# A change to a kernel

A Trainium2 kernel in raw Bass. Each change is traced through the code before it is run; then its result is given, and at the end why.

## The inputs

From the reference program:

~~~python
kernel_name = 'mk_prb_d1_jaxref_r4_4902b3'
_drawn_inputs = setup_inputs
def setup_inputs(seed: int=0):
    np.random.seed(seed)
    _w = jnp.asarray
    def _L0_attn_setup():
        import jax, jax.numpy as jnp
        import numpy as np
        DIM = 256
        H = 16
        HD = DIM // H // 2
        LAMBDA_INIT = 0.8 - 0.6 * float(np.exp(-0.3 * 0))
        EPS = 1e-05
        def _rms_norm(x, w, eps):
            return x * jax.lax.rsqrt(jnp.mean(jnp.square(x), axis=-1, keepdims=True) + eps) * w
        key = jax.random.key(seed)
        ks = jax.random.split(key, 9)
        B, N = (4, 1024)
        return {'x': jax.random.normal(ks[0], (B, N, DIM), jnp.float32), 'w_qkv': jax.random.normal(ks[1], (3 * DIM, DIM), jnp.float32) * 0.02, 'w_proj': jax.random.normal(ks[2], (DIM, DIM), jnp.float32) * 0.02, 'b_proj': jnp.zeros((DIM,), jnp.float32), 'lambda_q1': jax.random.normal(ks[3], (HD,), jnp.float32) * 0.1, 'lambda_k1': jax.random.normal(ks[4], (HD,), jnp.float32) * 0.1, 'lambda_q2': jax.random.normal(ks[5], (HD,), jnp.float32) * 0.1, 'lambda_k2': jax.random.normal(ks[6], (HD,), jnp.float32) * 0.1, 'sub_norm_w': jnp.ones((2 * HD,), jnp.float32)}
    _L0_attn_in = _L0_attn_setup()
    def _L0_ffn_setup():
        import jax, jax.numpy as jnp
        import numpy as np
        B, S, D, E, F = (4, 512, 256, 8, 1024)
        key = jax.random.key(seed)
        k0, k1, k2, k3 = jax.random.split(key, 4)
        x = jax.random.normal(k0, (B, S, D), dtype=jnp.float32)
        wg = jax.random.normal(k1, (D, E), dtype=jnp.float32) * 0.02
        w_gate = jax.random.normal(k2, (E, D, F), dtype=jnp.float32) * 0.02
        w_down = jax.random.normal(k3, (E, F, D), dtype=jnp.float32) * 0.02
        return {'x': x, 'wg': wg, 'w_gate': w_gate, 'w_down': w_down}
    _L0_ffn_in = _L0_ffn_setup()
    _d = {'L0_attn_x': _L0_attn_in['x'], 'L0_attn_w_qkv': _L0_attn_in['w_qkv'], 'L0_attn_w_proj': _L0_attn_in['w_proj'], 'L0_attn_b_proj': _L0_attn_in['b_proj'], 'L0_attn_lambda_q1': _L0_attn_in['lambda_q1'], 'L0_attn_lambda_k1': _L0_attn_in['lambda_k1'], 'L0_attn_lambda_q2': _L0_attn_in['lambda_q2'], 'L0_attn_lambda_k2': _L0_attn_in['lambda_k2'], 'L0_attn_sub_norm_w': _L0_attn_in['sub_norm_w'], 'L0_ffn_wg': _L0_ffn_in['wg'], 'L0_ffn_w_gate': _L0_ffn_in['w_gate'], 'L0_ffn_w_down': _L0_ffn_in['w_down']}
    _x0 = _d['L0_attn_x']
    _d['L0_attn_x'] = jax.random.normal(jax.random.fold_in(jax.random.key(seed), 1), (4, 1024, 256), dtype=_x0.dtype)
    del _x0
    return _d
def setup_inputs(seed=0):
    import zlib
    import numpy as np
    out = dict(_drawn_inputs(seed))
    spreads = {'L0_attn_b_proj': (0.0, 0.1), 'L0_attn_sub_norm_w': (1.0, 0.2)}
    factors = {'L0_attn_lambda_q1': 64.0,
     'L0_attn_lambda_k1': 64.0,
     'L0_attn_lambda_q2': 8.0,
     'L0_attn_lambda_k2': 8.0}
    for name, (base, spread) in spreads.items():
        noise = np.random.default_rng([zlib.crc32(name.encode()), seed]).standard_normal(out[name].shape)
        drawn = base * np.exp(spread * noise) if base else spread * noise
        out[name] = jnp.asarray(drawn.astype(out[name].dtype))
    for name, factor in factors.items():
        out[name] = (out[name] * factor).astype(out[name].dtype)
    return out
~~~

## The kernel

This version passes the check below. Parts that the changes do not touch are left out, as marked.

~~~python
from contextlib import ExitStack
import numpy as np
import concourse.bass as bass
from concourse import mybir
P = 128
F32 = mybir.dt.float32
F32R = mybir.dt.float32r
BF16 = mybir.dt.bfloat16
I32 = mybir.dt.int32
ALU = mybir.AluOpType
ACT = mybir.ActivationFunctionType
AX = mybir.AxisListType
B, N, D = 4, 1024, 256
H, HD = 16, 8
VW = 2 * HD
T = B * N
NT = T // P
TB = N // P
KC = D // P
E, F = 8, 1024
C = 2 * T // E
FC = F // P
G = B * H
NTERM = 6
STACK = NTERM * HD
NEG = 2
SLOTS = 4
PSLOTS = 8
PV_FIRST, PV_LAST = 9, 37
TURN_AT = 5
INVERT_AT = 7
# ... lines 32 to 37 stand in the diff
STEPS = 2 * KG
NO_MAXIMUM_AT = (1, 5, 6, 12, 16, 21, 25, 30)
HALVES = STEPS - len(NO_MAXIMUM_AT)
VP = VW + 1
QUAD = 32
LAMBDA_INIT = 0.8 - 0.6 * float(np.exp(-0.3 * 0))
EPS = 1e-5
SCALE = float(HD) ** -0.5
# ... lines 46 to 54 left out
NPART = 3
PARTS = 3
TILES = E * C // P
GROUP = 8
BETWEEN = 18
# ... lines 60 to 62 left out
HIGH_AT = (10, 11)
GATES_AT, GELU_AT = 12, 13
HEAD_AT = 5
FIRST_CODE = 134 * 2 ** 7
TO_INTEGER = 3.0 * 2.0 ** 22
RUNS = ((0, 3, 0), (3, 2, 1), (5, 1, 2))
HEAD_DMAS = 2 * 2 * len(RUNS)
# ... lines 70 to 75 stand in the diff
        def sb(name, shape, dt):
            return ctx.enter_context(nc.sbuf_tensor(name, shape, dt))
        def sem(name):
            return ctx.enter_context(nc.semaphore(name))
        q_stack = nc.dram_tensor("q_stack", (NPART, G, 2, HD, N), BF16, kind="Internal").ap()
        k_stack = nc.dram_tensor("k_stack", (NPART, G, 2, HD, N), BF16, kind="Internal").ap()
        full_stack = nc.dram_tensor("full_stack", (G, FULL, 2, N), BF16, kind="Internal").ap()
        v_heads = nc.dram_tensor("v_heads", (G, P, TB, VP), F32, kind="Internal").ap()
        token_rows = nc.dram_tensor("token_rows", (T, D), F32, kind="Internal").ap()
        expert_rows = nc.dram_tensor("expert_rows", (E * C, D), F32, kind="Internal").ap()
        SLAB_X, SLAB_T, SLAB_V, SLAB_R = NT * D, KC * T, 2 * W_PART + 2 * H * TB * VP, 3 * 4 * CH
        slab_at = -(-nc.sbuf_base // 32) * 32
        sb("slab", [P, SLAB_X + SLAB_T + SLAB_V + SLAB_R], F32)
        def at(name, columns, first):
            return nc.alloc_sbuf_tensor_at(name, [P, columns], F32, offset=slab_at + 4 * first)
        def rounded_at(name, columns, first):
            return nc.alloc_sbuf_tensor_at(name, [P, columns], F32R, offset=slab_at + 4 * first)
        arena_x = at("arena_x", SLAB_X, 0)
        arena_t = at("arena_t", SLAB_T, SLAB_X)
        arena_v = at("arena_v", SLAB_V, SLAB_X + SLAB_T)
        arena_r = at("arena_r", SLAB_R, SLAB_X + SLAB_T + SLAB_V)
        arena_q = sb("arena_q", [P, 5 * N], F32)
        qk_ring = sb("qk_ring", [P, MAX_SLOTS, 2, N], BF16)
        later_slots = arena_q[:, :].bitcast(BF16).rearrange("p (k i n) -> p k i n", k=5, i=2)
        v_ring = sb("v_ring", [P, SLOTS, 2, TB, VP], F32)
        slabs_r = arena_r[:, :].rearrange("p (a n) -> p a n", a=3)
        xn = arena_x[:, :].rearrange("p (t d) -> p t d", t=NT)
        acc = xn
# ... lines 104 to 107 left out
        V_STAGE = H * TB * VP
        v_stage = [slab[:, first:first + V_STAGE].rearrange("p (h t w) -> p h t w", h=H, t=TB)
                   for slab, first in ((arena_v, 2 * W_PART), (arena_v, 2 * W_PART + V_STAGE), (arena_r, 4 * CH))]
        w_ring = [arena[:, 0:4 * W_PART].rearrange("p (w i n) -> p w i n", w=2, i=2) for arena in (arena_v, arena_x)]
        w_parts = [rounded_at(f"w_parts{s}", 4 * W_PART, first)[:, :].rearrange("p (w i n) -> p w i n", w=2, i=2)
                   for s, first in ((0, SLAB_X + SLAB_T), (1, 0))]
        gate_parts = [w_parts[s][:, 0].rearrange("p i (k f) -> p i k f", k=KC) for s in range(2)]
        down_parts = [w_parts[s][:, 1].rearrange("p i (f d) -> p i f d", f=FC) for s in range(2)]
        att = arena_v[:, 0:G * TB * VW].rearrange("p (t g w) -> p t g w", t=TB, g=G)
        att_rows = arena_v[:, 0:G * TB * VW].rearrange("p (t n) -> p t n", t=TB)
        parts = arena_q[:, 0:PARTS * 3 * N // 2].bitcast(BF16).rearrange("p (s c n) -> p s c n", s=PARTS, c=3)
        rest = sb("rest", [P, 2, N], F32)
        w_qk = sb("w_qk", [P, KC, 2 * D], F32)
        max_qk = [qk_ring[:, k] for k in range(MAX_SLOTS)]
        score_qk = [later_slots[:, k] for k in range(SCORE_SLOTS)]
        w_v_router = sb("w_v_router", [P, KC, D + E], F32)
# ... lines 124 to 126 left out
        lam_in = sb("lam_in", [P, 4, HD], F32)
        lam_prod = sb("lam_prod", [P, 2, HD], F32)
# ... lines 129 to 134 left out
        before = sb("before", [P, P], BF16)
        ones_bf = sb("ones_bf", [P, N], BF16)
# ... lines 137 to 141 left out
        logits = sb("logits", [P, NT, E], F32)
        lg_work = sb("lg_work", [P, NT, E], F32)
        lg_rest = sb("lg_rest", [P, NT, E], F32)
        expert_m8 = sb("expert_m8", [P, E], F32)
# ... lines 146 to 148 left out
        mask = sb("mask", [P, 2, NT, E], F32)
        mask_bf = sb("mask_bf", [P, 2, NT, E], BF16)
        earlier = sb("earlier", [P, 2, NT + 1, E], BF16)
# ... lines 152 to 157 left out
        slot = sb("slot", [P, 2, NT], F32)
# ... lines 159 to 172 left out
        row_half = sb("row_half", [P, 2, 2, 2 * TB], F32)
        row_neg = sb("row_neg", [P, 2, 2 * TB], F32)
        neg_parts = sb("neg_parts", [P, 2, 2, NEG, TB], BF16)
        neg_blocks = sb("neg_blocks", [P, 2, QUAD], BF16)
        neg_halves = neg_parts[:].rearrange("p k s a t -> p k (s a t)").rearrange("p k (a u) -> p k a u", a=NEG)
        o_turned_sb = sb("o_turned_sb", [P, 2, TB, QUAD], F32)
        inv_sum = sb("inv_sum", [P, 2, TB], F32)
        o_scaled = sb("o_scaled", [P, 2, TB, VW], F32)
        o_head = sb("o_head", [P, TB, VW], F32)
        o_square = sb("o_square", [P, TB, VW], F32)
        gathered = sb("gathered", [P, 2, 2, D], F32)
        sq_sum = sb("sq_sum", [P, G * TB], F32)
# ... lines 185 to 253 left out
        max_in = [sem(f"max_in{i}") for i in range(MAX_SLOTS)]
        score_in = [sem(f"score_in{i}") for i in range(SCORE_SLOTS)]
        v_in = [sem(f"v_in{i}") for i in range(SLOTS)]
        ones_set = sem("ones_set")
        neg_in = [sem(f"neg_in{i}") for i in range(MAX_SLOTS)]
        full_out = [sem(f"full_out{i}") for i in range(MAX_SLOTS)]
# ... lines 260 to 266 left out
        st_psum = sem("st_psum")
        exp_done = sem("exp_done")
        pv_done = sem("pv_done")
        o_cleared = sem("o_cleared")
        o_turned = sem("o_turned")
        inv_ready = sem("inv_ready")
        lam_applied = sem("lam_applied")
        scaled_ready = sem("scaled_ready")
# ... lines 275 to 281 stand in the diff
        xb_ready = sem("xb_ready")
        estimated = sem("estimated")
        root_step = sem("root_step")
        normed = sem("normed")
        ot_psum = sem("ot_psum")
        ot_copied = sem("ot_copied")
        ot_ready = sem("ot_ready")
# ... lines 289 to 292 left out
        x_tiles = x.rearrange("b (t p) d -> p (b t) d", p=P)
        out_tiles = out.rearrange("b (t p) d -> p (b t) d", p=P)
        N_SMALL = 4
        ROOT_HEADS = ((0, H), (H, 2 * H), (2 * H, 3 * H), (3 * H, G - 4), (G - 4, G))
# ... lines 297 to 301 left out
        LN_CHUNK = 8
        LATE_HALVES = 2 * (2 * TB * G - EARLY)
        halves_before = [min(LATE_HALVES, HALVES * (step // STEPS) + step % STEPS - sum(k < step % STEPS for k in NO_MAXIMUM_AT))
                         for step in range(STEPS * G + 1)]
        join_steps = [next(step for step in range(STEPS * G + 1) if halves_before[step] >= 2 * 2 * TB * (h + 1 - EARLY_HEADS))
                      for h in range(G)]
        def pv_step(kg):
            return PV_FIRST + kg * (PV_LAST - PV_FIRST) // (KG - 1)
        def half_at(g, i):
            step = STEPS * g + i
# ... lines 312 to 315 left out
        def neg_turn_step(h):
            return join_step(h) + (30 if h < G - 4 else 16)
        def invert_step(g):
            return STEPS * (g + 1) + INVERT_AT
        def join_chunk(h):
            return (2 * TB * h + 2 * TB - 1) // BETWEEN + 1
        def store_step(h):
            return neg_turn_step(h) // STEPS + 1
        def score_load_step(h):
            return max(h - SCORE_SLOTS + 1, store_step(h) if h in late_heads else 0)
# ... lines 326 to 332 stand in the diff
            return 2 * ((n + 1) % 3)
        def rows_bank(n):
            return ROWS_BANK if n > 0 else FIRST_ROWS_BANK
        late_heads = range(next(h for h in range(G) if join_chunk(h) >= 2 * E), G)
        def from_first(eng, s, value):
            if not isinstance(value, int) or value > 0:
                eng.wait_ge(s, value)
        def root_columns(k):
            return slice(TB * ROOT_HEADS[k][0], TB * ROOT_HEADS[k][1])
# ... lines 342 to 345 left out
        def half_of(n):
            g, j = divmod(n, STEPS)
# ... lines 348 to 356 left out
        def _(sp):
            w_columns = w_qkv_t.rearrange("(k p) n -> p k n", p=P)
            sp.dma_start(w_v_router[:, :, D:D + E], wg.rearrange("(k p) e -> p k e", p=P)).then_inc(w_v_in, 16)
            for i in range(NT // LN_CHUNK):
                tiles = slice(LN_CHUNK * i, LN_CHUNK * (i + 1))
                if i >= 2:
                    sp.wait_ge(x_in[i - 2], 16)
                sp.dma_start(xn[:, tiles, :], x_tiles[:, tiles, :]).then_inc(x_in[i], 16)
# ... lines 365 to 373 left out
            def store_rows(b):
                sp.wait_ge(xn_ready, TB * (b + 1))
                sp.dma_start(token_rows[b * N:(b + 1) * N, :].rearrange("(t p) d -> p t d", p=P),
                             xn[:, b * TB:(b + 1) * TB, :]).then_inc(xn_out, 16)
            def store_v(b):
                sp.wait_ge(v_copied, TB * (b + 1))
                sp.dma_start(v_heads[b * H:(b + 1) * H].rearrange("h p t w -> p h (t w)"),
                             v_stage[b % 3].rearrange("p h t w -> p h (t w)")).then_inc(v_out[b % 3], 16)
            for b in range(B - 1):
                store_rows(b)
            store_v(0)
            store_rows(B - 1)
# ... lines 386 to 419 stand in the diff
                if g < EARLY_HEADS:
                    for s in range(2):
                        rows = max_qk[k][HALF * s + STACK:HALF * s + SROWS, 0, :].rearrange("r (t b i) -> r t b i", b=P // QUAD, i=QUAD)
                        for b in range(P // QUAD):
                            first = QUAD * b + NEG * TB * s
                            sp.dma_start(rows[:, :, b, :], neg_blocks[first:first + NEG * TB, g % 2, :]).then_inc(neg_in[k], 16)
                else:
                    for b in range(P // QUAD):
# ... lines 428 to 437 stand in the diff
                return rows[bass.ds(n * CH, CH), :].rearrange("(t p) d -> p t d", p=P)
            for b in range(B):
                for m in range(4):
                    n = 4 * b + m
                    stack = q_stack if m < 2 else k_stack
                    g0 = b * H + (m % 2) * (H // 2)
                    sp.wait_ge(parts_ready, n + 1)
                    sp.dma_start(stack[:, g0:g0 + H // 2].rearrange("j g s d n -> (g s d) j n"), parts[:, n % PARTS]).then_inc(parts_out[n % PARTS], 16)
                    if n == 2:
                        sp.wait_ge(v_out[0], 32)
                        for s in (1, 2):
                            sp.wait_ge(v_out[s], 16)
                        load_down(0, 0)
                    if n == HEAD_AT:
                        sp.wait_ge(ones_set, 1)
# ... lines 453 to 459 stand in the diff
            load_gate(1, 1)
            load_down(1, 1)
            def expert_step(n):
                e, s = n // 2, n % 2
                if n + 1 < MAX_SLOTS:
                    load_for_max(n + 1)
                for h in range(late_heads.start):
                    if join_chunk(h) + 1 == n:
# ... lines 468 to 476 stand in the diff
                sp.wait_ge(down_copied, 4 * n + 4)
                sp.dma_start(chunk(expert_rows, n), rows_out[:, s]).then_inc(rows_stored[s], 16)
                if s == 1 and e + 2 < E:
                    sp.wait_ge(down_psum, 4 * n + 4)
                    load_gate(e + 2, e % 2)
# ... lines 482 to 510 stand in the diff
                sp.wait_ge(y_ready, t + OUT_TILES)
                sp.dma_start(out_tiles[:, t:t + OUT_TILES, :], acc[:, t:t + OUT_TILES, :]).then_inc(stored, 16)
            sp.wait_ge(stored, 16 * NT // OUT_TILES)
        @block.gpsimd
        def _(pool):
            nc.gpsimd.memset(zeros, 0.0).then_inc(consts, 1)
            nc.gpsimd.memset(ones_bf[:], 1.0).then_inc(consts, 1)
# ... lines 518 to 524 left out
            nc.gpsimd.iota(expert_m8[:], pattern=[[1, E]], base=-E, channel_multiplier=0,
# ... lines 526 to 535 left out
            for k in range(MAX_SLOTS):
                nc.gpsimd.memset(max_qk[k], 1.0).then_inc(ones_set, 1)
# ... lines 538 to 545 left out
            pool.wait_ge(xn_out, 16 * B)
# ... lines 547 to 553 left out
            for s in range(PARTS):
                pool.wait_ge(parts_out[s], stored_by(4 * B - 1, s))
            pool.wait_ge(qk_psum, 4 * B)
            def scale_heads(g):
                pool.wait_ge(inv_ready, g + 1)
                nc.gpsimd.tensor_tensor(inv_sum[:], inv_sum[:], half_factor[:].unsqueeze(2).broadcast_to([P, 2, TB]),
                                        ALU.mult).then_inc(lam_applied, 1)
                pool.wait_ge(lam_applied, g + 1)
                nc.gpsimd.tensor_tensor(o_scaled[:], o_turned_sb[:, :, :, 0:VW],
                                        inv_sum[:].unsqueeze(3).broadcast_to([P, 2, TB, VW]), ALU.mult).then_inc(scaled_ready, 1)
# ... lines 564 to 568 left out
            def square_sums(g):
# ... lines 570 to 574 left out
                w, n = VW // 2, 1
                while w > 1:
                    pool.wait_ge(sq_step, 4 * g + n)
                    nc.gpsimd.tensor_tensor(o_square[:, :, 0:w], o_square[:, :, 0:w], o_square[:, :, w:2 * w],
                                            ALU.add).then_inc(sq_step, 1)
                    w, n = w // 2, n + 1
                pool.wait_ge(sq_step, 4 * g + n)
# ... lines 582 to 589 stand in the diff
                    for s in range(2):
                        pool.wait_ge(rows_stored[s], 16 * E)
                if t >= 2:
                    pool.wait_ge(acc_ready, 2 * (t - 1))
                nc.gpsimd.indirect_dma_start(
                    out=gathered[:, t % 2, c, :], out_offset=None, in_=expert_rows,
                    in_offset=bass.IndirectOffsetOnAxis(ap=slot_i[:, c, t:t + 1], axis=0)).then_inc(gather_in[t % 2], 16)
            def combine(u):
# ... lines 598 to 601 left out
                for c in range(2):
# ... lines 603 to 607 left out
                    nc.gpsimd.tensor_tensor(acc[:, u, :], acc[:, u, :], gathered[:, u % 2, c, :],
# ... lines 609 to 624 left out
            def normalize_heads(k):
                first, last = ROOT_HEADS[k]
                heads = att[:, :, first:last, :]
                factors = inv_rms[:, root_columns(k)].rearrange("p (h t) -> p t h", h=last - first)
                pool.wait_ge(root_step, ROOT_STEPS * (k + 1))
                nc.gpsimd.tensor_tensor(heads, heads, factors.unsqueeze(3).broadcast_to([P, TB, last - first, VW]),
# ... lines 631 to 636 left out
            def neg_split(g):
                whole, one = row_neg[:, g % 2, :], ones_bf[:, 0:2 * TB]
# ... lines 639 to 657 left out
            for n in range(2 * E):
                hidden_low(n, 0)
                hidden_low(n, 1)
                for h in range(late_heads.start):
                    if join_chunk(h) == n:
# ... lines 663 to 665 left out
                if n // 2 + 1 < E:
                    next_weights_low(n)
                if n + 2 < 2 * E:
                    find_rows(n + 2)
            for g in range(G):
                for h in late_heads:
                    if (g == 0 or invert_step(g - 1) < join_step(h)) and join_step(h) <= invert_step(g):
                        neg_split(h)
                if g + 1 in ROOT_AT:
                    refine_root(ROOT_AT.index(g + 1))
                    normalize_heads(ROOT_AT.index(g + 1))
# ... lines 677 to 690 left out
        def _(act):
            def deviation(i):
                tiles = slice(LN_CHUNK * i, LN_CHUNK * (i + 1))
                act.wait_ge(var_ready, i + 1)
                nc.scalar.activation(std[:, tiles], mean_var[:, tiles, 1], ACT.Sqrt).then_inc(std_ready, 1)
            def copy_v(n):
                act.wait_ge(v_psum, n + 1)
                b, t = n // TB, n % TB
# ... lines 699 to 701 left out
                nc.scalar.copy(logits[:, n, :], banks[:, 4 + n % 4, D:D + E]).then_inc(v_copied, 1)
# ... lines 703 to 729 left out
            def first_weights_high(which, loaded):
                act.wait_ge(loaded[0], 16)
# ... lines 732 to 734 left out
            for n in range(4 * B):
# ... lines 736 to 738 left out
                if n + 1 < 4 * B:
# ... lines 740 to 752 left out
            def next_weights_high(n):
                s, which = 1 - n // 2 % 2, n % 2
                loaded = gate_in if which == 0 else down_in
                act.wait_ge(loaded[s], 16 * (n // 4) + 16 * (1 + n // 2 % 2))
                nc.scalar.copy(w_parts[s][:, which, HI], w_ring[s][:, which, LO]).then_inc(w_high, 1)
            for n in range(2 * E):
                for f in range(FC):
# ... lines 760 to 763 left out
                    if n == 0 and f == 1:
                        middle(4 * B - 1)
                if n // 2 + 1 < E:
                    next_weights_high(n)
                if n + 1 < 2 * E:
# ... lines 769 to 771 left out
            def attention_step(g):
                for i in range(STEPS):
                    kg, qh = divmod(i, 2)
                    if qh == 0 and KG * g + kg >= PSLOTS:
                        act.wait_ge(pv_done, KG * g + kg - PSLOTS + 1)
                    act.wait_ge(st_psum, STEPS * g + i + 1)
                    nc.scalar.activation(probs[:, kg % PSLOTS, qh, :], banks[:, st_bank(STEPS * g + i), :],
                                         ACT.Exp).then_inc(exp_done, 1)
            for g in range(G):
                attention_step(g)
# ... lines 782 to 787 left out
        def _(dve):
# ... lines 789 to 793 left out
            def mean_variance(i):
                dve.wait_ge(x_in[i], 16)
                tiles = range(LN_CHUNK * i, LN_CHUNK * (i + 1))
                for t in tiles:
                    last = nc.vector.bn_stats(stats[:, t, :], xn[:, t, :])
                link(last)
                for t in tiles:
                    last = nc.vector.bn_aggr(mean_var[:, t, :], stats[:, t, :])
                link(last)
                var = mean_var[:, LN_CHUNK * i:LN_CHUNK * (i + 1), 1]
                nc.vector.tensor_scalar(var, var, EPS, None, ALU.add).then_inc(var_ready, 1)
            def normalize(i):
                tiles = slice(LN_CHUNK * i, LN_CHUNK * (i + 1))
                dve.wait_ge(std_ready, i + 1)
                link(nc.vector.reciprocal(rstd[:, tiles], std[:, tiles]))
# ... lines 809 to 823 left out
            def over_experts(ap, tiles):
                return ap.unsqueeze(2).broadcast_to([P, tiles, E])
            m8 = expert_m8[:].unsqueeze(1).broadcast_to([P, GROUP, E])
            def choose(c, lg, tiles):
                work = lg_work[:, tiles, :]
                link(nc.vector.tensor_reduce(top[:, c, tiles], lg, AX.X, ALU.max))
                link(nc.vector.tensor_tensor(work, lg, over_experts(top[:, c, tiles], GROUP), ALU.is_equal))
                link(nc.vector.tensor_tensor(work, work, m8, ALU.mult))
                link(nc.vector.tensor_reduce(choice_m8[:, c, tiles], work, AX.X, ALU.min))
                link(nc.vector.tensor_tensor(mask[:, c, tiles, :], m8, over_experts(choice_m8[:, c, tiles], GROUP), ALU.is_equal))
            for i in range(NT // GROUP):
                tiles = slice(GROUP * i, GROUP * (i + 1))
                dve.wait_ge(v_copied, GROUP * (i + 1))
                choose(0, logits[:, tiles, :], tiles)
                link(nc.vector.scalar_tensor_tensor(out=lg_rest[:, tiles, :], in0=mask[:, 0, tiles, :], scalar=-3.0e38,
                                                    in1=logits[:, tiles, :], op0=ALU.mult, op1=ALU.add))
                choose(1, lg_rest[:, tiles, :], tiles)
                link(nc.vector.tensor_copy(mask_bf[:, :, tiles, :], mask[:, :, tiles, :]))
                for t in range(GROUP * i, GROUP * (i + 1)):
                    last = nc.vector.tensor_tensor(earlier[:, :, t + 1, :], earlier[:, :, t, :], mask_bf[:, :, t, :], ALU.add)
                    if t + 1 < NT:
                        link(last)
            last.then_inc(mask_ready, 1)
# ... lines 847 to 858 left out
            def find_slots():
# ... lines 860 to 864 left out
                link(nc.vector.tensor_scalar(slot[:], choice_m8[:], float(E), float(C), ALU.add, ALU.mult))
                link(nc.vector.tensor_tensor(slot[:], slot[:], loc[:], ALU.add))
                nc.vector.tensor_copy(slot_i[:], slot[:])
                link(nc.vector.tensor_scalar(slot_tile[:], slot[:], 0.5 - P / 2, 1.0 / P, ALU.add, ALU.mult))
                link(nc.vector.tensor_scalar(slot_tile[:], slot_tile[:], TO_INTEGER, None, ALU.add))
                link(nc.vector.tensor_scalar(slot_tile[:], slot_tile[:], TO_INTEGER, None, ALU.subtract))
                nc.vector.scalar_tensor_tensor(out=low_bf[:], in0=slot_tile[:], scalar=-float(P), in1=slot[:],
# ... lines 872 to 874 left out
            def over(ap, rows):
                return ap[:].rearrange("p c t -> p (c t)").unsqueeze(1).broadcast_to([P, rows, 2 * NT])
            HALF_S, QUARTER = TILES // 2, P // 4
            def tile_is(h):
                rows = slice(h * HALF_S, (h + 1) * HALF_S)
                nc.vector.tensor_tensor(tile_side[:, rows, :], numbers[:, rows.start + 1:rows.stop + 1, :], over(tile_bf, HALF_S),
                                        ALU.is_equal).then_inc(sides_ready, 1)
            def tile_tokens(h):
                rows = slice(h * HALF_S, (h + 1) * HALF_S)
                dve.wait_ge(code_step, 6)
                dve.wait_ge(sides_ready, 6)
                nc.vector.tensor_tensor(tile_side[:, rows, :], tile_side[:, rows, :], over(token_code, HALF_S),
                                        ALU.mult).then_inc(sides_ready, 1)
            def low_is(q):
                rows = slice(q * QUARTER, (q + 1) * QUARTER)
                nc.vector.tensor_tensor(low_side[:, rows, :], numbers[:, rows, :], over(low_bf, QUARTER),
# ... lines 891 to 905 left out
            for n in range(4 * B):
# ... lines 907 to 923 left out
                if n + 1 < 4 * B:
# ... lines 925 to 943 left out
            def smax(m):
                g, j = divmod(m, 2 * TB)
# ... lines 946 to 951 left out
            def half_max(n):
                g, u, h = half_of(n)
                dve.wait_ge(half_psum, n + 1)
                if n % STEPS == 0:
# ... lines 956 to 958 left out
            def neg_join(g):
                if g < EARLY_HEADS:
                    dve.wait_ge(smax_done, 2 * TB * (g + 1))
                else:
                    dve.wait_ge(half_done, STEPS * (g + 1 - EARLY_HEADS))
# ... lines 964 to 967 left out
            def neg_turn(g):
                dve.wait_ge(neg_ready, 2 * g + 2)
                if g >= 2:
                    dve.wait_ge(neg_in[(g - 2) % MAX_SLOTS], neg_landed(g - 2))
# ... lines 972 to 977 left out
            def expert_step(n):
                e, s = n // 2, n % 2
                first = BETWEEN * n
                for h in range(late_heads.start):
                    if join_chunk(h) == n:
                        neg_join(h)
                for j in range(3):
                    smax(first + j)
                if n == 0:
                    split_low(4 * B - 1)
                for j in range(3, 6):
                    smax(first + j)
                for h in range(late_heads.start):
                    if join_chunk(h) == n:
                        neg_turn(h)
                for j in range(6, 12):
                    smax(first + j)
                if n + 1 < 2 * E:
# ... lines 996 to 999 left out
                for j in range(12, 15):
                    smax(first + j)
                down_sum(n, 1)
                down_sum(n, 2)
                for j in range(15, 18):
                    smax(first + j)
# ... lines 1006 to 1008 left out
            for n in range(2 * E):
                expert_step(n)
            dve.wait_ge(down_copied, 8 * E)
            nc.vector.memset(o_columns(), 0.0).then_inc(o_cleared, 1)
            def o_turn(g):
                dve.wait_ge(pv_done, KG * (g + 1))
                from_first(dve, scaled_ready, g)
# ... lines 1016 to 1026 left out
            def add_projected(t):
                dve.wait_ge(acc_ready, 2 * t + 2)
                dve.wait_ge(y_psum, t + 1)
                nc.vector.tensor_tensor(acc[:, t, :], banks[:, Y_BANKS[t % 3], 0:D], acc[:, t, :], ALU.add).then_inc(y_ready, 1)
            def attention_step(g):
                for i in range(STEPS):
                    for h in late_heads:
                        if join_step(h) == STEPS * g + i:
                            neg_join(h)
                    n = half_at(g, i)
                    if n is not None:
                        half_max(n)
                    if i == TURN_AT and g > 0:
                        o_turn(g - 1)
                    if i == INVERT_AT and g > 0:
                        o_invert(g - 1)
                    if g in ROOT_AT and i == 8:
                        estimate_root(ROOT_AT.index(g))
                    for h in late_heads:
                        if neg_turn_step(h) == STEPS * g + i:
                            neg_turn(h)
            for g in range(G):
                attention_step(g)
# ... lines 1050 to 1053 left out
            for t in range(NT + LEAD):
                if t == 0:
                    o_turn(G - 1)
                if t < NT:
                    tile_low(t)
                if t == 0:
                    o_invert(G - 1)
# ... lines 1061 to 1065 left out
        def _(pe):
            pe.wait_ge(consts, 4)
            def v_and_logits(quad):
                for n in range(4 * quad, 4 * quad + 4):
                    if n >= 4:
                        pe.wait_ge(v_copied, n - 3)
                    for c in range(KC):
                        mm = pe.matmul(banks[:, 4 + n % 4, 0:D + E], xn_t[:, c, n * P:(n + 1) * P], w_v_router[:, c, :],
# ... lines 1074 to 1090 left out
            def count_earlier():
# ... lines 1092 to 1095 left out
                pe.matmul(counts[:, NT * E:2 * NT * E], ones_bf[:, 0:P], earlier[:, 0, NT, :].unsqueeze(1).broadcast_to([P, NT, E]),
# ... lines 1097 to 1103 left out
            def turn_rows(n):
                s = n % 2
                pe.wait_ge(rows_in_s[s], 64 * (n // 2 + 1))
                from_first(pe, rows_t_ready, 2 * n)
# ... lines 1108 to 1111 left out
            def qk_tokens(b, c, half):
                return xn_t[:, c, b * N + half * CH:b * N + (half + 1) * CH]
            def q_tokens(b, c, half):
                return xn_t[:, c, b * N:(b + 1) * N].rearrange("p (t q i) -> p q t i", t=TB, q=P // QUAD)[:, 2 * half:2 * half + 2]
            pe.wait_ge(w_qk_in, 16)
            for n in range(4 * B):
# ... lines 1118 to 1122 left out
                for half in range(2):
                    for c in range(KC):
                        mm = pe.matmul(banks[:, qk_bank(n) + half, :], w_qk[:, c, m * P:(m + 1) * P],
                                       qk_tokens(b, c, half) if m >= 2 else q_tokens(b, c, half),
# ... lines 1127 to 1134 left out
            def expert_smax(n, j):
                m = BETWEEN * n + j
                g = m // (2 * TB)
                if m % (2 * TB) == 0:
                    pe.wait_ge(max_in[g % MAX_SLOTS], HEAD_DMAS * 16 * (g // MAX_SLOTS + 1))
                if j == 2:
                    from_first(pe, down_copied, 4 * n)
                elif j == 12:
                    pe.wait_ge(gelu_done, FC * (n + 1) + 2)
                elif j == 14:
                    if n + 1 < 2 * E:
# ... lines 1146 to 1148 left out
                else:
                    from_first(pe, smax_done, first_of_bank(m))
# ... lines 1151 to 1154 left out
            def smax_matmuls(m):
                g, j = divmod(m, 2 * TB)
                qt, h = j // 2, j % 2
                for s in range(2):
                    rows = slice(HALF * s, HALF * s + STACK)
                    mm = pe.matmul(banks[:, smax_bank(m) + s, :], max_qk[g % MAX_SLOTS][rows, 0, qt * P:(qt + 1) * P],
                                   max_qk[g % MAX_SLOTS][rows, 1, h * CH:(h + 1) * CH], start=True, stop=True)
                mm.then_inc(smax_psum, 1)
            def half_scores(n):
                g, u, h = half_of(n)
                if n % STEPS == 0:
                    pe.wait_ge(max_in[g % MAX_SLOTS], HEAD_DMAS * 16 * (g // MAX_SLOTS + 1))
                if n >= len(HALF_BANKS):
                    pe.wait_ge(half_done, n - len(HALF_BANKS) + 1)
                for c in range(2):
                    for s in range(2):
                        rows = slice(HALF * s, HALF * s + STACK)
                        column = HALF * (1 - s) + QUAD * c
                        mm = pe.matmul(banks[column:column + QUAD, half_bank(n), :],
                                       max_qk[g % MAX_SLOTS][rows, 0, KEYS * u + QUAD * c:KEYS * u + QUAD * (c + 1)],
                                       max_qk[g % MAX_SLOTS][rows, 1, h * CH:(h + 1) * CH], start=True, stop=True)
                mm.then_inc(half_psum, 1)
            def scores_t(g, kg, qh):
                i = 2 * kg + qh
                pe.wait_ge(exp_done, STEPS * g + i + 1)
                for c in range(2):
                    for s in range(2):
                        rows = slice(HALF * s, HALF * s + SROWS)
                        column = HALF * s + QUAD * c
                        mm = pe.matmul(banks[column:column + QUAD, st_bank(STEPS * g + i), :],
                                       score_qk[g % SCORE_SLOTS][rows, 1, KEYS * kg + QUAD * c:KEYS * kg + QUAD * (c + 1)],
                                       score_qk[g % SCORE_SLOTS][rows, 0, qh * CH:(qh + 1) * CH], start=True, stop=True)
                mm.then_inc(st_psum, 1)
            def pv(g, kg):
                if kg == 0:
                    from_first(pe, o_turned, g)
                    pe.wait_ge(v_in[g % SLOTS], 32 * (g // SLOTS + 1))
                pe.wait_ge(exp_done, STEPS * g + 2 * kg + 2 + len(ST_BANKS))
                for c in range(4):
                    columns = slice(c % 2 * CH // 2, (c % 2 + 1) * CH // 2)
                    for s in range(2):
                        rows = slice(KEYS * s, KEYS * (s + 1))
                        mm = pe.matmul(o_columns()[QUAD * c:QUAD * c + VP, s, :], v_ring[rows, g % SLOTS, kg % 2, kg // 2, :],
                                       probs[rows, kg % PSLOTS, c // 2, columns], start=(kg == 0), stop=(kg == KG - 1),
                                       skip_group_check=True)
                mm.then_inc(pv_done, 1)
            def down_tile(n, f, t):
# ... lines 1202 to 1207 left out
                tokens = slice(t * P, (t + 1) * P)
# ... lines 1209 to 1214 left out
            def expert_step(n):
                e = n // 2
                if n % 2 == 0:
                    if e == 0:
                        pe.wait_ge(rest_ready, 4 * B - 1)
# ... lines 1220 to 1225 left out
                for f in range(FC):
# ... lines 1227 to 1232 left out
                    if n == 0 and f == 0:
                        pe.wait_ge(rest_ready, 4 * B)
# ... lines 1235 to 1246 left out
                if n + 1 < 2 * E:
# ... lines 1248 to 1270 left out
            for n in range(2 * E):
                expert_step(n)
            pe.wait_ge(down_copied, 8 * E)
            pe.wait_ge(o_cleared, 1)
            def pv_before(g, i):
                for kg in range(KG):
                    if g > 0 and pv_step(kg) == STEPS + i:
                        pv(g - 1, kg)
                for kg in range(KG):
                    if pv_step(kg) == i:
                        pv(g, kg)
            def turn_tile(t):
                if t == 0:
                    pe.wait_ge(half_done, LATE_HALVES)
                pe.wait_ge(normed, t // TB + 1 if t < NT - TB else len(ROOT_HEADS))
                if t >= OT_SLOTS:
                    pe.wait_ge(ot_ready, t - OT_SLOTS + 1)
                for c in range(KC):
                    mm = pe.transpose(banks[:, OT_TURN_BANK + t % OT_SLOTS, c * P:(c + 1) * P],
                                      att_rows[:, t % TB, t // TB * D + c * P:t // TB * D + (c + 1) * P], ident[:])
                mm.then_inc(ot_psum, 1)
            def project_tile(t, c):
                if c == 0:
                    if t == 0:
                        pe.wait_ge(proj_split, 2)
                        pe.wait_ge(o_turned, G)
                    pe.wait_ge(ot_ready, t + 1)
                    if t >= 3:
                        pe.wait_ge(y_ready, t - 2)
                for i, (o, w) in enumerate(TERMS):
                    mm = pe.matmul(banks[:, Y_BANKS[t % 3], 0:D], o_parts[:, t % OT_SLOTS, o, c, :], proj_parts[:, w, c, :],
                                   start=(c == 0 and i == 0), stop=(c == KC - 1 and i == len(TERMS) - 1))
# ... lines 1303 to 1309 stand in the diff
                    scores_t(g, kg, qh)
                    n = half_at(g, i)
                    if n is not None:
                        half_scores(n)
            for g in range(G):
                attention_step(g)
            for kg in range(KG):
                if pv_step(kg) >= STEPS:
                    pv(G - 1, kg)
# ... lines 1319 to 1324 left out
def kernel(L0_attn_x, L0_attn_w_qkv, L0_attn_w_proj, L0_attn_b_proj, L0_attn_lambda_q1, L0_attn_lambda_k1,
# ... lines 1326 to 1330 left out
    arrays = {
# ... lines 1332 to 1334 left out
        "b_proj": np.broadcast_to(np.asarray(L0_attn_b_proj), (P, D)),
        "lambdas": np.broadcast_to(lambdas, (P, 4 * HD)),
# ... lines 1337 to 1346 left out
    args["out"] = nc.dram_tensor("y_out_dram", (B, N, D), F32, kind="ExternalOutput").ap()
# ... lines 1348 to 1350 left out
~~~

## The check

Each version is built for the chip and then run in the instruction-level simulator with its race detector on. The run must end, and the outputs must be finite and agree with the reference within bounds. A version can fail by a data race, a semaphore race, a deadlock, NaN or inf, wrong values, a read of memory that it has not written, or a refusal by the build. The simulator fills memory that was never written with NaN and refuses most reads of bytes that still belong to an earlier tile.

## Change 1, to the kernel above

~~~diff
--- before.py
+++ after.py
@@ -32,6 +32,7 @@
 MAX_SLOTS = 4
 SCORE_SLOTS = 3
 EARLY_HEADS = 18
+PHASES = 8
 EARLY = 2 * 8 * EARLY_HEADS
 KEYS = 64
 KG = N // KEYS
@@ -70,6 +71,8 @@
 HALF = 64
 SROWS = STACK + NEG
 FULL = HALF + SROWS
+PIECES = ((0, 25), (25, SROWS), (HALF, HALF + 25), (HALF + 25, FULL))
+X_PIECES = 16
 def build_program(nc, x, w_qkv_t, w_proj_t, b_proj, lambdas, norm_w, wg, w_gate, w_down, out):
     ctx = ExitStack()
     with ctx:
@@ -275,7 +278,7 @@
         o_summed = sem("o_summed")
         att_ready = sem("att_ready")
         sq_step = sem("sq_step")
-        x_again = sem("x_again")
+        x_again = [sem(f"x_again{i}") for i in range(B)]
         gather_in = [sem(f"gather_in{i}") for i in range(2)]
         acc_ready = sem("acc_ready")
         sq_ready = sem("sq_ready")
@@ -326,7 +329,7 @@
         def neg_landed(h):
             return 16 * sum(8 if k < EARLY_HEADS else 4 for k in range(h % MAX_SLOTS, h + 1, MAX_SLOTS))
         def full_landed(h):
-            return 16 * (h // MAX_SLOTS + 1)
+            return 16 * len(PIECES) * (h // MAX_SLOTS + 1)
         def stored_by(n, s):
             return 16 * ((n - s) // PARTS + 1)
         def qk_bank(n):
@@ -386,34 +389,39 @@
             load_gate(0, 0)
             for b in range(1, B):
                 store_v(b)
-            def load_plane(slot, loaded, g, s, plane):
-                for at, terms, part in RUNS:
-                    row = HALF * s + at * HD
-                    to = slot[row:row + terms * HD, plane, :]
-                    if plane == 0:
-                        rows = q_stack[part:part + 1, g, s].broadcast_to([terms, HD, N])
-                    else:
-                        rows = k_stack[0:terms, g, s]
-                    sp.dma_start(to, rows).then_inc(loaded, 16)
-            def load_for_max(g):
-                k = g % MAX_SLOTS
+            def load_run(g, s, plane, run):
+                at, terms, part = RUNS[run]
+                row = HALF * s + at * HD
+                to = max_qk[g % MAX_SLOTS][row:row + terms * HD, plane, :]
+                if plane == 0:
+                    rows = q_stack[part:part + 1, g, s].broadcast_to([terms, HD, N])
+                else:
+                    rows = k_stack[0:terms, g, s]
+                sp.dma_start(to, rows).then_inc(max_in[g % MAX_SLOTS], 16)
+            def load_plane(g, s, plane):
+                for run in range(len(RUNS)):
+                    load_run(g, s, plane, run)
+            def free_for_max(g):
                 if g < MAX_SLOTS:
                     sp.wait_ge(ones_set, g + 1)
                 else:
-                    sp.wait_ge(full_out[k], full_landed(g - MAX_SLOTS))
+                    sp.wait_ge(full_out[g % MAX_SLOTS], full_landed(g - MAX_SLOTS))
+            def load_for_max(g):
+                free_for_max(g)
                 for s in range(2):
                     for plane in range(2):
-                        load_plane(max_qk[k], max_in[k], g, s, plane)
-            def load_for_scores(g):
+                        load_plane(g, s, plane)
+            def load_score_piece(g, piece):
                 k = g % SCORE_SLOTS
-                sp.wait_ge(full_out[g % MAX_SLOTS], full_landed(g))
-                if g >= SCORE_SLOTS:
-                    sp.wait_ge(st_psum, STEPS * (g - SCORE_SLOTS + 1))
-                sp.dma_start(score_qk[k][0:FULL], full_stack[g]).then_inc(score_in[k], 16)
-            def load_v(g):
-                for s in range(2):
-                    sp.dma_start(v_ring[KEYS * s:KEYS * (s + 1), g % SLOTS].rearrange("k i t w -> k i (t w)"),
-                                 v_heads[g].rearrange("(i k) t w -> k i (t w)", i=2)).then_inc(v_in[g % SLOTS], 16)
+                first, last = PIECES[piece]
+                if piece == 0:
+                    sp.wait_ge(full_out[g % MAX_SLOTS], full_landed(g))
+                    if g >= SCORE_SLOTS:
+                        sp.wait_ge(st_psum, STEPS * (g - SCORE_SLOTS + 1))
+                sp.dma_start(score_qk[k][first:last], full_stack[g, first:last]).then_inc(score_in[k], 16)
+            def load_v_half(g, s):
+                sp.dma_start(v_ring[KEYS * s:KEYS * (s + 1), g % SLOTS].rearrange("k i t w -> k i (t w)"),
+                             v_heads[g].rearrange("(i k) t w -> k i (t w)", i=2)).then_inc(v_in[g % SLOTS], 16)
             def neg_rows_in(g):
                 k = g % MAX_SLOTS
                 sp.wait_ge(neg_turned, g + 1)
@@ -428,10 +436,12 @@
                         first = HALF * (1 - b // 2) + STACK
                         rows = max_qk[k][first:first + NEG, 0, :].rearrange("r (u b i) -> r u b i", b=2, i=QUAD)
                         sp.dma_start(rows[:, :, b % 2, :], neg_blocks[QUAD * b:QUAD * (b + 1), g % 2, :]).then_inc(neg_in[k], 16)
-            def store_full(g):
+            def store_piece(g, piece):
                 k = g % MAX_SLOTS
-                sp.wait_ge(neg_in[k], neg_landed(g))
-                sp.dma_start(full_stack[g], max_qk[k][0:FULL]).then_inc(full_out[k], 16)
+                first, last = PIECES[piece]
+                if piece == 0:
+                    sp.wait_ge(neg_in[k], neg_landed(g))
+                sp.dma_start(full_stack[g, first:last], max_qk[k][first:last]).then_inc(full_out[k], 16)
             def load_down(e, s):
                 sp.dma_start(w_ring[s][:, 1, LO].rearrange("p (f d) -> p f d", f=FC), w_down[bass.ds(e, 1)].rearrange("e (k p) d -> p (e k) d", p=P)).then_inc(down_in[s], 16)
             def chunk(rows, n):
@@ -453,7 +463,7 @@
                         for s in (0, 2):
                             sp.wait_ge(parts_out[s], stored_by(s, s))
                     if HEAD_AT <= n < HEAD_AT + 4:
-                        load_plane(max_qk[0], max_in[0], 0, (n - HEAD_AT) // 2, (n - HEAD_AT) % 2)
+                        load_plane(0, (n - HEAD_AT) // 2, (n - HEAD_AT) % 2)
             for s in range(PARTS):
                 sp.wait_ge(parts_out[s], stored_by(4 * B - 1, s))
             sp.wait_ge(map_psum, 1)
@@ -468,9 +478,11 @@
                         load_for_max(h + MAX_SLOTS)
                 for h in range(SCORE_SLOTS):
                     if join_chunk(h) + 2 == n:
-                        load_for_scores(h)
+                        for piece in range(len(PIECES)):
+                            load_score_piece(h, piece)
                 if n < SLOTS:
-                    load_v(n)
+                    for half in range(2):
+                        load_v_half(n, half)
                 for h in range(late_heads.start):
                     if join_chunk(h) == n:
                         neg_rows_in(h)
@@ -482,29 +494,58 @@
                     load_down(e + 2, e % 2)
                 for h in range(late_heads.start):
                     if join_chunk(h) == n:
-                        store_full(h)
+                        for piece in range(len(PIECES)):
+                            store_piece(h, piece)
             for n in range(2 * E):
                 expert_step(n)
-            sp.dma_start(acc, x_tiles).then_inc(x_again, 16)
-            def attention_step(g):
+            X_TILES = NT // X_PIECES
+            def load_x(j):
+                tiles = slice(X_TILES * j, X_TILES * (j + 1))
+                sp.dma_start(acc[:, tiles, :], x_tiles[:, tiles, :]).then_inc(x_again[j * B // X_PIECES], 16)
+            def max_runs(g, h, phase, phases):
+                runs = [(s, plane, run) for s in range(2) for plane in range(2) for run in range(len(RUNS))]
+                share = len(runs) // len(phases)
+                at = phases.index(phase)
+                if at == 0:
+                    free_for_max(h)
+                for s, plane, run in runs[share * at:share * (at + 1)]:
+                    load_run(h, s, plane, run)
+            def attention_phase(g, phase):
+                from_first(sp, st_psum, STEPS * g + STEPS // PHASES * phase)
                 for h in late_heads:
+                    if neg_turn_step(h) // STEPS + 1 == g and phase == 0:
+                        neg_rows_in(h)
                     if store_step(h) == g:
-                        store_full(h)
-                for h in range(late_heads.start):
-                    if g == 0 and join_chunk(h) + 1 >= 2 * E:
-                        load_for_max(h + MAX_SLOTS)
+                        if h < G - 4 and 1 <= phase <= 4:
+                            store_piece(h, phase - 1)
+                        if h >= G - 4 and phase == 1:
+                            for piece in range(len(PIECES)):
+                                store_piece(h, piece)
                 for h in range(SCORE_SLOTS, G):
                     if score_load_step(h) == g:
-                        load_for_scores(h)
+                        if h < G - 4 and phase >= 4:
+                            load_score_piece(h, phase - 4)
+                        if h >= G - 4 and phase in (4, 5):
+                            for piece in range(2 * (phase - 4), 2 * (phase - 3)):
+                                load_score_piece(h, piece)
                 if 1 <= g <= G - SLOTS:
-                    sp.wait_ge(pv_done, KG * g)
-                    load_v(g - 1 + SLOTS)
+                    if phase == 2:
+                        sp.wait_ge(pv_done, KG * g)
+                        load_v_half(g - 1 + SLOTS, 0)
+                    if phase == 3:
+                        load_v_half(g - 1 + SLOTS, 1)
+                for h in range(late_heads.start):
+                    if g == 0 and join_chunk(h) + 1 >= 2 * E and phase < 4:
+                        max_runs(g, h + MAX_SLOTS, phase, (0, 1, 2, 3))
                 for h in late_heads:
-                    if store_step(h) == g and h + MAX_SLOTS < G:
-                        load_for_max(h + MAX_SLOTS)
-                for h in late_heads:
-                    if neg_turn_step(h) // STEPS == g:
-                        neg_rows_in(h)
+                    if store_step(h) == g and h + MAX_SLOTS < G and phase >= 5:
+                        max_runs(g, h + MAX_SLOTS, phase, (5, 6, 7))
+                for j in range(X_PIECES):
+                    if (g, phase) == ((0, 2 * j) if j < X_PIECES // B else (j, 0)):
+                        load_x(j)
+            def attention_step(g):
+                for phase in range(PHASES):
+                    attention_phase(g, phase)
             for g in range(G):
                 attention_step(g)
             for t in range(0, NT, OUT_TILES):
@@ -582,8 +623,8 @@
                 nc.gpsimd.tensor_tensor(sq_sum[:, TB * g:TB * (g + 1)], o_square[:, :, 0], o_square[:, :, 1],
                                         ALU.add).then_inc(sq_ready, 1)
             def add_bias(t):
-                if t == 0:
-                    pool.wait_ge(x_again, 16)
+                if t % TB == 0:
+                    pool.wait_ge(x_again[t // TB], 16 * X_PIECES // B)
                 nc.gpsimd.tensor_tensor(acc[:, t, :], acc[:, t, :], b_sb[:], ALU.add).then_inc(xb_ready, 1)
             def gather(t, c):
                 if t == 0 and c == 0:
@@ -1303,7 +1344,7 @@
                 if c == KC - 1:
                     mm.then_inc(y_psum, 1)
             def attention_step(g):
-                pe.wait_ge(score_in[g % SCORE_SLOTS], 16 * (g // SCORE_SLOTS + 1))
+                pe.wait_ge(score_in[g % SCORE_SLOTS], 16 * len(PIECES) * (g // SCORE_SLOTS + 1))
                 for i in range(STEPS):
                     kg, qh = divmod(i, 2)
                     pv_before(g, i)
~~~

### Trace

1. The hunks, in order.
 - Constants: `PHASES = 8`, four row `PIECES`, and `X_PIECES = 16`.
 - `x_again` becomes four semaphores.
 - `full_landed` is scaled by 4.
 - SP helpers: max loads are split into runs, score loads and full stores into pieces, and V loads into halves. `PIECES` touches `max_qk`, `full_stack` and `score_qk`.
 - The head-0 call uses the new `load_plane` signature.
 - The expert steps loop over pieces and halves.
 - The single x load becomes 16 loads inside the attention loop. Each attention step becomes eight phases gated on `st_psum`, and `neg_rows_in` moves one group later.
 - Pool's `add_bias` waits once per 8 tiles.
 - PE's `score_in` wait is scaled by 4.

2. Rows. `STACK` = 48, `SROWS` = 50 and `FULL` = 114, so `PIECES` is (0,25), (25,50), (64,89), (89,114). Rows 50..63 are neither stored nor loaded any more. Is any of them read? `scores_t` uses `slice(HALF * s, HALF * s + SROWS)`, which is rows 0..49 and 64..113. `full_stack` is read only by `load_score_piece`, with the same bounds. The stale rows are never operands. Each DMA has shape [25, 2, N] on both sides, and the operands are DRAM and SBUF, both legal for a DMA.

3. `full_out`. Each head makes four stores, +64 in all, and `full_landed(h)` = 64*(h//4+1). The Trainium skill's DMA page says completion is not FIFO per issuing engine, and an intermediate count does not say which bytes have landed. Can a wait pass on a mix of two heads? Head h+4's stores need `neg_in` for h+4, and on SP they follow `free_for_max(h + 4)`, which waits for `full_landed(h)`. So the four of h are complete before any of h+4 is issued, and each wait is a total.

4. `score_in`. Head g adds 64, and PE waits for 64*(g//3+1). Head g+3's first piece waits `st_psum` >= 32*(g+1), which PE reaches only after its own `score_in` wait for g and all its score reads. Pieces 1..3 follow piece 0 on SP in program order, so the wait covers them. The slot reuse closes in the same way.

5. Max loads. RUNS gives 3 runs, times 2 planes and 2 halves, = 12 = `HEAD_DMAS`. Phases (5,6,7) take 4 each, and (0,1,2,3) take 3 each, so all 12 are issued. `free_for_max` runs at the first of these phases. `full_landed(h)` implies that all four stores have read the slot, and those stores follow the negative rows, which come after the join, hence after PE's half scores of h (for h below `EARLY_HEADS`, after its `smax_matmuls`).

6. Late heads. `join_chunk(15)` = 255//18+1 = 15 and `join_chunk(16)` = 16, so `late_heads` starts at 16. In g = 0, h = 15 satisfies `join_chunk(h) + 1 >= 16`, and head 19 loads in phases 0..3. Its store was issued in expert step 15, and its `full_landed(15)` = 256.

7. Can the `st_psum` gates starve PE? `KG` = 16, `STEPS` = 32, `HALVES` = 24, and a phase is 4 steps. Head H's halves begin at group 32(H-18)/24. Head 19 begins at 1.33, and its last runs need only step 12. Head 20 begins at 2.67. Its load follows head 16, whose join is at about step 0 and whose turn is at about 30, so `store_step` = 1 and the last runs are gated at group 1.88. In general, from h = 17 on, head h+4 begins at 4(h-17)/3+4, and its last run is gated no later than about 4(h-17)/3+2.82. PE never waits for a load gated on its own later step. The body of `join_step` is partly left out; this uses the printed `join_steps`.

8. The moved `neg_rows_in` now runs in phase 0 of `neg_turn_step(h) // STEPS + 1`, the same group as `store_step`, before `store_piece`. DVE's `neg_turn(h)` waits for the negative rows of h-2. Two heads are about 85 steps apart, and the delay to the next group is at most 32, so the request is issued first. For the ends: h = 61 turns at group 59.17 while 59's rows go out at 57. h = 63 has LATE_HALVES = 1472 = 61*24+8. At i = 11 three skipped steps precede, so the join is at step 1963, the turn at 1979 and the store in group 62.

9. Last score loads. h = 59: join 1792, turn 1822, store 57, load 57 in phases 4..7; used at 59. h = 60: store 58, load 58. h = 61: store and load 60, phases 4 and 5. h = 62: 61. h = 63: 62, with the final piece gated at step 62*32+20, before group 63. For h >= 60 all four stores go out in phase 1. For smaller h, store piece 3 and score piece 0 share phase 4 when the groups coincide, and the store loop is printed first, so the `full_out` wait has its producer issued.

10. V loads. Phase 2 waits `pv_done` >= 16g. `pv_step(15)` = 37, so PV of g-1 ends at step 5 of group g, before step 8. Both halves follow that wait, and the slot is needed only at g+3. `v_in` still receives 32 per head.

11. X loads. `X_TILES` = 2. j = 0..3 go at (0,0), (0,2), (0,4), (0,6) and j = 4..15 at (j,0). Semaphore j//4 receives four increments of 16, and `16 * X_PIECES // B` = 64; tiles 8b..8b+7 match `t // TB`. Bytes of `arena_x` were `w_ring[1]`; expert step 15 on SP waits `down_copied` >= 64, the final projection results, before the first load. That ordering survives.

12. Could pool reach `add_bias(t)` too early, blocking `scale_heads`, DVE, PE and then the SP gate? One tile per group would need `x_again[1]` at g = 8, issued by g = 7; tile 16 needs g = 11, and tile 24 needs g = 15. That is consistent. A schedule of two tiles per group would close a cycle, but the call site is among the omitted lines and no printed line shows one. This stays the open risk.

13. Other SP waits. `neg_turned` depends on DVE steps in the previous group and on pool's split, with no later SP request in its chain. `from_first` skips value 0. Three new semaphores are small against the 256 on the core, of which some are reserved, though the total cannot be formed. No SBUF tensor is added.

14. Weighing. No certain fault is found: totals agree, slot reuse is guarded, and gates precede uses. The riskiest new access is the phased reload of the `max_qk` slot after four separate stores, closed by `sp.wait_ge(full_out[g % MAX_SLOTS], full_landed(g - MAX_SLOTS))`. The residual danger is a hang through the unseen placement of `add_bias`. The forecast is a pass.

Verdict before the run: it passes the check (chance of passing: 82 in 100).

### Result

The version passed the check. It also gave the right result on a Trainium2 chip.

## Why change 1 passed

A near version failed with a semaphore race:

~~~text
SemaphoreRace: SP (I-720) increments semaphore 199:x_again from 16 to 32 and is not ordered after Pool (I-3501)'s wait for it >= 16, which can be met by SP (I-684) (incremented it to 16) and also by this update: on hardware the wait may pass after either.
~~~

From that version to this one:

~~~diff
--- before.py
+++ after.py
@@ -279,5 +279,5 @@
         att_ready = sem("att_ready")
         sq_step = sem("sq_step")
-        x_again = sem("x_again")
+        x_again = [sem(f"x_again{i}") for i in range(B)]
         gather_in = [sem(f"gather_in{i}") for i in range(2)]
         acc_ready = sem("acc_ready")
@@ -502,5 +502,5 @@
             def load_x(j):
                 tiles = slice(X_TILES * j, X_TILES * (j + 1))
-                sp.dma_start(acc[:, tiles, :], x_tiles[:, tiles, :]).then_inc(x_again, 16)
+                sp.dma_start(acc[:, tiles, :], x_tiles[:, tiles, :]).then_inc(x_again[j * B // X_PIECES], 16)
             def max_runs(g, h, phase, phases):
                 runs = [(s, plane, run) for s in range(2) for plane in range(2) for run in range(len(RUNS))]
@@ -541,6 +541,7 @@
                     if store_step(h) == g and h + MAX_SLOTS < G and phase >= 5:
                         max_runs(g, h + MAX_SLOTS, phase, (5, 6, 7))
-                if phase == 0 and g < X_PIECES:
-                    load_x(g)
+                for j in range(X_PIECES):
+                    if (g, phase) == ((0, 2 * j) if j < X_PIECES // B else (j, 0)):
+                        load_x(j)
             def attention_step(g):
                 for phase in range(PHASES):
@@ -623,6 +624,6 @@
                                         ALU.add).then_inc(sq_ready, 1)
             def add_bias(t):
-                if t % (NT // X_PIECES) == 0:
-                    pool.wait_ge(x_again, 16 * (t // (NT // X_PIECES) + 1))
+                if t % TB == 0:
+                    pool.wait_ge(x_again[t // TB], 16 * X_PIECES // B)
                 nc.gpsimd.tensor_tensor(acc[:, t, :], acc[:, t, :], b_sb[:], ALU.add).then_inc(xb_ready, 1)
             def gather(t, c):
~~~

The easiest place to break was the x load that the change cuts into 16 DMAs while Pool already adds the bias. The near version counted all of them on one `x_again`, and Pool waited for `16 * (t // (NT // X_PIECES) + 1)`, so its first wait was for 16. The message names that pair: SP (I-720) raises the semaphore from 16 to 32 and is not ordered after Pool (I-3501)'s wait for 16, which SP (I-684) or this update can meet.

The rule comes from the message, and the Trainium skill's DMA page supports it: DMAs in flight on one semaphore mix their engines' increments, so a partial count does not tell which transfer landed.

In the passing version `load_x` increments `x_again[j * B // X_PIECES]`, so each semaphore gets exactly four increments, 64 in all. `add_bias` waits once per 8 tiles for `16 * X_PIECES // B`, which is 64. No later increment exists on that semaphore, so only all four together meet the wait. The other split transfers keep the same form: `full_landed` is a total of 64 per use of a slot, and a slot's next stores follow `free_for_max`, which waits for that total.

The trace in hindsight. The forecast was right. Step 11 decided it: four increments of 16 per `x_again` semaphore against a wait for 64, with `j//4` matched to `t // TB`. Step 3 supplied the rule on partial counts and applied it to `full_out`. Step 8's "about 85 steps apart" does not hold for every pair: by the printed `join_steps`, heads 16 and 18 join at steps 0 and 43 and turn at 30 and 73, only 43 apart, which still exceeds the delay of at most 32. Step 8 also has a false number: "h = 61 turns at group 59.17". By the printed `join_steps` the join is at step 1877 and the turn at 1893, which is group 59.156; the store in group 60 stands. Step 12 left a hang open on the unprinted call site of `add_bias`; the pass settles that doubt for this version. Steps 7 to 9 took `join_step` from the printed `join_steps`, since its body is partly left out.

To carry over. When one DMA is cut into pieces that a consumer uses while later pieces are still being issued, check that each wait asks for everything its semaphore can have received by then, apart from increments ordered after those the wait counts. A wait for a partial count on a shared semaphore can be met by a later piece that is ordered neither after the wait nor after the pieces it counts.
